# A change to a kernel

A Trainium2 kernel in raw Bass. Each change is traced through the code before it is run; then its result is given, and at the end why.

## The inputs

From the reference program:

~~~python
kernel_name = 'mk_gps_d2_gnn_r32_6c3144'
~~~

The reference program's inputs, by name, type and shape:

~~~text
x: float32 [3125, 256]
src: int32 [50000]
dst: int32 [50000]
edge_weight: float32 [50000]
L0_gnn_Ws: float32 [4, 256, 64]
L0_gnn_bs: float32 [4, 64]
L0_gnn_aw: float32 [4, 129]
L0_gnn_ab: float32 [4]
L0_mix_W_qkv: float32 [256, 768]
L0_mix_b_qkv: float32 [768]
L0_mix_W_out: float32 [256, 256]
L0_mix_b_out: float32 [256]
L0_ffn_gate_w: float32 [256, 16]
L0_ffn_gate_b: float32 [16]
L0_ffn_w1: float32 [16, 256, 512]
L0_ffn_b1: float32 [16, 512]
L0_ffn_w2: float32 [16, 512, 256]
L0_ffn_b2: float32 [16, 256]
L0_ffn_gamma: float32 [256]
L0_ffn_beta: float32 [256]
L1_gnn_W: float32 [256, 256]
L1_gnn_att_src: float32 [4, 64]
L1_gnn_att_dst: float32 [4, 64]
L1_gnn_bias: float32 [256]
L1_mix_w_norm1: float32 [256]
L1_mix_w_qkv: float32 [256, 768]
L1_mix_w_out: float32 [256, 256]
L1_mix_b_out: float32 [256]
L1_mix_w_norm2: float32 [256]
L1_ffn_Wr: float32 [256, 8]
L1_ffn_br: float32 [8]
L1_ffn_W1: float32 [8, 256, 512]
L1_ffn_b1: float32 [8, 512]
L1_ffn_W2: float32 [8, 512, 256]
L1_ffn_b2: float32 [8, 256]
L1_ffn_gamma: float32 [256]
L1_ffn_beta: float32 [256]
~~~

## The kernel

This version passes the check below. Parts that the changes do not touch are left out, as marked.

~~~python
from contextlib import ExitStack
import concourse.bass as bass
from concourse import mybir
F32 = mybir.dt.float32
I32 = mybir.dt.int32
U32 = mybir.dt.uint32
BF16 = mybir.dt.bfloat16
ALU = mybir.AluOpType
ACT = mybir.ActivationFunctionType
AX = mybir.AxisListType.X
P = 128
NN = 3125
# ... lines 13 to 19 left out
EC = -(-NE // P)
ELAST = NE - (P - 1) * EC
EVEN = 112
NARROW = 50
# ... lines 24 to 29 left out
B1 = 32
G1_BINS = -(-NN // B1)
G1_N = (NE + G1_BINS * (P - 1)) // P
# ... lines 33 to 38 left out
assert R1 * TN >= G1_BINS
# ... lines 40 to 64 left out
TOPK = 2
# ... lines 66 to 74 left out
        self.eng, self.sem, self.n, self.off = eng, sem, 0, None
    def done(self, ins):
        ins.then_inc(self.sem, 1)
        self.n += 1
        return ins
    def value(self):
        return self.n if self.off is None else self.off + self.n
    def settle(self):
        self.eng.wait_ge(self.sem, self.value())
# ... lines 84 to 94 left out
def spread(ap, *shape):
    return ap.to_broadcast(list(shape))
# ... lines 97 to 101 left out
def pair_bins(o, low, unit, high, bins, npairs):
    o.done(o.eng.tensor_scalar(high, bins, float(npairs), None, ALU.is_ge))
    o.settle()
    o.done(o.eng.scalar_tensor_tensor(low, high, -float(npairs), bins, ALU.mult, ALU.add))
    o.done(o.eng.tensor_scalar(unit, high, float(PACKED - 1), 1.0, ALU.mult, ALU.add))
    o.settle()
def count_pairs(o, low, unit, packed, junk, first, n):
    o.settle()
    for j in range(n):
        o.done(o.eng.scalar_tensor_tensor(junk[:, j], low, float(first + j), unit, ALU.is_equal, ALU.mult,
                                          accum_out=packed[:, first + j:first + j + 1]))
def rank_bases(o, first, total, prefix, groups, start, one, size, nbins):
# ... lines 114 to 121 left out
    o.done(o.eng.tensor_scalar(first, start, float(size), -1.0, ALU.mult, ALU.add))
# ... lines 123 to 150 left out
def split_index(o, whole, rest, key, size):
# ... lines 152 to 155 left out
    o.done(o.eng.scalar_tensor_tensor(rest, whole, -float(size), key, ALU.mult, ALU.add))
    o.settle()
def sorted_rows(o, row, tile, lane, slot, tiles):
    split_index(o, tile, lane, slot, P)
    o.done(o.eng.scalar_tensor_tensor(row, lane, float(tiles), tile, ALU.mult, ALU.add))
# ... lines 161 to 190 left out
def scatter_records(pool, to, row, record, s_scat, begin, end, s_rows=None, groups=(), stops=()):
# ... lines 192 to 196 left out
        for at, sem, value in stops:
# ... lines 198 to 204 left out
def place_digits(o, row, record, lane, edge, high, low, key, slot, tile):
    v = o.eng
    o.done(v.tensor_copy(slot, row))
    o.done(v.scalar_tensor_tensor(key, record[:, :, 0], float(B1), record[:, :, 1], ALU.mult, ALU.add))
# ... lines 209 to 216 left out
    o.done(v.scalar_tensor_tensor(low, high, -float(DIGIT), key, ALU.mult, ALU.add))
    o.settle()
def number_tiles(o, tiles, iota):
    wide = G1_N + 1
    for n in range(-(-wide // P)):
        at = slice(n * P, min(wide, (n + 1) * P))
        o.done(o.eng.tensor_scalar(tiles[:, at], iota[:, 0:at.stop - at.start], float(n * P - 1), None, ALU.add))
# ... lines 224 to 244 left out
    def sem(self, name):
        self.sems.append(self.nc.alloc_semaphore(f"{self.stage}_{name}"))
        return self.sems[-1]
def stage_project0(nc, a, k):
    with ExitStack() as ctx:
# ... lines 250 to 262 left out
        ones = m.sb("ones", [P, EC])
        iota_g = m.sb("iota_g", [P, G1_N])
        reached = m.sb("reached", [P, G1_N])
        column = m.sb("column", [P, 1])
        wide = m.sb("wide", [P, G0_BINS, NARROW])
        fresh = m.sb("fresh", [P, G0_BINS, NARROW])
        edge = m.sb("edge", [P, G0_BINS])
        bin_of0 = m.sb("bin_of0", [P, EC], BF16)
        bin_of1 = m.sb("bin_of1", [P, EC], BF16)
        packed = m.sb("packed", [P, PAIRS1])
        bin_unit = rest[:].bitcast(BF16)[:, 0:EC]
        record0 = m.sb("record0", [P, EC, 4])
        row0 = m.sb("row0", [P, EC], I32)
        cnt = m.sb("cnt", [P, P])
        prefix = m.sb("prefix", [P, P])
        total = m.sb("total", [P, P])
        groups = m.sb("groups", [P, P])
        start = m.sb("start", [P, P])
        first = m.sb("first", [P, P])
        pad = m.sb("pad", [P, 4 * G0_TILES])
        pad1 = m.sb("pad1", [P, 2 * G1_N])
        spots = m.sb("spots", [P, G0_TILES])
        place = m.sb("place", [P, 3, PLACED0])
        plane = m.sb("plane", [P, 3, G0_TILES])
        away = m.sb("away", [P, 2, P])
        lit = m.sb("lit", [P, 2, P])
        marks2 = m.sb("marks", [P, 2, 2, P])
        apart = m.sb("apart", [P, 2, G0_TILES])
        tile_is2 = m.sb("tile_is", [P, 2, G0_TILES])
        in_wide, in_fresh = wide[:].rearrange("p b c -> p (b c)"), fresh[:].rearrange("p b c -> p (b c)")
        tile_is = [tile_is2[:, 0], tile_is2[:, 1], in_wide[:, 0:G0_TILES], in_fresh[:, 0:G0_TILES]]
        marks = [marks2[:, 0], marks2[:, 1]] + [t[:, G0_TILES:G0_TILES + 2 * P].rearrange("p (n l) -> p n l", n=2) for t in (in_wide, in_fresh)]
        zrow = m.sb("zrow", [P, D])
        st = m.sb("st", [NP, TN, 6])
        mean = m.sb("mean", [NP, TN])
        rstd = m.sb("rstd", [NP, TN])
        tmp = m.sb("tmp", [NP, TN])
        w = m.sb("w", [P, DC, 4 * D])
        wa = m.sb("wa", [P, DC, 2, H])
        wprod = m.sb("wprod", [P, D])
        awb = m.sb("awb", [P, H, 2 * HD + 1])
        bias = m.sb("bias", [NP, 4 * D])
        biasa = m.sb("biasa", [NP, 2, H])
        wout = m.sb("wout", [P, DC, D])
        bout = m.sb("bout", [NP, D])
        xn = m.sb("xn", [NP, D])
        xT = m.sb("xT", [P, DC, NP])
        qk = m.sb("qk", [NP, 2, D])
        qkc = m.sb("qkc", [NP, 2, D])
        sums = m.sb("sums", [NP, 2])
        ksum = m.sb("ksum", [NP, 1])
        k2 = m.sb("k2", [NP, D])
        k4 = m.sb("k4", [NP, D])
        q4 = m.sb("q4", [NP, D])
        qsum = m.sb("qsum", [NP, TN])
        q4sum = m.sb("q4sum", [NP, TN])
        q2 = m.sb("q2", [NP, TN, D])
        v = m.sb("v", [NP, TN, D])
        feat = m.sb("feat", [NP, ROW])
        kv = m.sb("kv", [P, DC, D])
        kvT = m.sb("kvT", [P, DC, D])
        kw = m.sb("kw", [P, DC, D])
        cnorm = m.sb("cnorm", [P, DC])
        qvT = m.sb("qvT", [P, 2, 4, NP])
        part = m.sb("part", [NP, 2, D])
        ps_place = m.ps("ps_place", [P, G0_TILES])
        ps_T = m.ps("ps_T", [P, 4, P])
        ps_rank = ps_T[:, 0:2]
        ps_qk = m.ps("ps_qk", [P, 2 * D])
        ps_vf = m.ps("ps_vf", [P, 2 * D])
        ps_a = m.ps("ps_a", [P, 2, H])
        ps_kv = m.ps("ps_kv", [P, DC, D])
        ps_cn = m.ps("ps_cn", [P, DC, 2])
        ps_mix = m.ps("ps_mix", [P, 2, D])
        ps_plane = [ps_mix[:].rearrange("p j d -> p (j d)")[:, 0:G0_TILES], ps_place]
        turned = [ps_T, ps_vf.rearrange("p (j n) -> p j n", j=4)]
        mixed = [ps_mix, ps_qk.rearrange("p (j d) -> p j d", j=2)]
        s_const = m.sem("const")
        s_none = m.sem("no_edges")
        s_x = m.sem("x")
        s_src = m.sem("edge_sources")
        s_edges = m.sem("edges")
        s_w = m.sem("weights")
# ... lines 346 to 351 stand in the diff
        s_base = m.sem("bases")
        s_col = m.sem("bin_starts")
        s_row = m.sem("bin_starts_turned")
        s_rows = m.sem("rows_known")
        s_place = m.sem("places_known")
        s_mark = m.sem("marks_made")
        s_put = m.sem("columns_placed")
        s_plane = m.sem("planes_kept")
        s_parts = m.sem("plane_parted")
        s_scat = [m.sem(f"scattered{i}") for i in range(2)]
        s_var = m.sem("variance")
        s_std = m.sem("std")
        s_xn = m.sem("normed")
        s_xT = m.sem("xT_made")
        s_xTs = m.sem("xT_kept")
        s_proj = m.sem("projected")
        s_evac = m.sem("projections_kept")
        s_sum = m.sem("qk_summed")
        s_cen = m.sem("negative_means")
        s_sq = m.sem("squared")
        s_k2 = m.sem("k2_ready")
        s_k4 = m.sem("k4_ready")
        s_kv = m.sem("kv_added")
        s_feat = m.sem("feature_row")
        s_tab = m.sem("table_written")
        s_kvd = m.sem("kv_done")
        s_kvs = m.sem("kv_kept")
        s_cn = m.sem("column_norms")
        s_kvT = m.sem("kvT_made")
        s_kvTs = m.sem("kvT_kept")
        s_kw = m.sem("kw_made")
        s_kws = m.sem("kw_kept")
        s_qn = m.sem("q_norm_square")
        s_qr = m.sem("q_norm")
        s_qvT = m.sem("qvT_made")
        s_qvTs = m.sem("qvT_kept")
        s_mix = m.sem("mixed")
        s_mixd = m.sem("mix_kept")
        s_v = m.sem("vector_steps")
        s_a = m.sem("scalar_steps")
        block = ctx.enter_context(nc.Block(no_gpsimd_drain=True))
        @block.sync
        def _(sp):
            sp.wait_ge(s_none, 3)
            for t, s, sem in ((src, a["src"], s_src), (dst, a["dst"], s_edges), (wgt, a["edge_weight"], s_edges)):
                whole_rows = s[0:(P - 1) * EC].rearrange("(p c) -> p c", p=P - 1)
                sp.dma_start(t[0:EVEN, :], whole_rows[0:EVEN, :]).then_inc(sem, 16)
                sp.dma_start(t[EVEN:P - 1, :], whole_rows[EVEN:, :]).then_inc(sem, 16)
                sp.dma_start(t[P - 1:P, 0:ELAST], s[(P - 1) * EC:NE].rearrange("(p c) -> p c", p=1)).then_inc(sem, 16)
            sp.wait_ge(s_list, 1)
            sp.dma_start(k["sorted0"][0:P * G0_TILES, :].rearrange("(p t) f -> p (t f)", p=P), pad[:]).then_inc(s_fill0, 16)
            x_rows = a["x"].rearrange("(p t) d -> p t d", p=NP)
            sp.dma_start(k["x"][0:EVEN], x_rows[0:EVEN]).then_inc(s_x, 16)
            sp.dma_start(k["x"][EVEN:NP], x_rows[EVEN:NP]).then_inc(s_x, 16)
            load_weight(sp, w[:, :, 0:3 * D], a["L0_mix_W_qkv"], s_w)
            for h in range(H):
                load_weight(sp, w[:, :, 3 * D + h * HD:3 * D + (h + 1) * HD], a["L0_gnn_Ws"][h], s_w)
            load_weight(sp, wout[:], a["L0_mix_W_out"], s_w)
            sp.dma_start(bias[:, 0:3 * D], a["L0_mix_b_qkv"].partition_broadcast(NP)).then_inc(s_w, 16)
            sp.dma_start(bias[:, 3 * D:], a["L0_gnn_bs"].rearrange("h o -> (h o)").partition_broadcast(NP)).then_inc(s_w, 16)
            sp.dma_start(bout[:], a["L0_mix_b_out"].partition_broadcast(NP)).then_inc(s_w, 16)
# ... lines 413 to 419 stand in the diff
                         spread(zrow[:].unsqueeze(1), P, X_N, D)).then_inc(s_fill, 16)
            sp.dma_start(k["sorted1"][0:P * G1_N, :].rearrange("(p t) f -> p (t f)", p=P), pad1[:]).then_inc(s_fill, 16)
            sp.sem_inc(s_tab, 16)
            with sp.Fori(0, TN) as t:
                sp.wait_ge(s_feat, t + 1)
                sp.dma_start(k["table"].rearrange("(p t) d -> p t d", p=NP)[:, bass.ds(t, 1), :],
                             feat[:].unsqueeze(1)).then_inc(s_tab, 16)
            sp.wait_ge(s_parts, 1)
            sp.dma_start(k["plane0"], plane[:].rearrange("p f t -> p (f t)")).then_inc(s_fill, 16)
            sp.wait_ge(s_tab, 16 * TN + 16)
            sp.wait_ge(s_fill, 64)
        @block.gpsimd
        def _(pool):
            nc.gpsimd.iota(k["iota"][:], [[1, P]], base=0, channel_multiplier=0,
                           allow_small_or_imprecise_dtypes=True).then_inc(s_const, 1)
            nc.gpsimd.iota(iota_g[:], [[1, G1_N]], base=0, channel_multiplier=0,
                           allow_small_or_imprecise_dtypes=True).then_inc(s_const, 1)
            nc.gpsimd.iota(k["number"][:], [[0, 1]], base=0, channel_multiplier=1,
                           allow_small_or_imprecise_dtypes=True).then_inc(s_const, 1)
            nc.gpsimd.iota(spots[:].rearrange("p (a b) -> p a b", b=SPREAD), [[0, G0_TILES // SPREAD], [1, SPREAD]], base=0,
                           channel_multiplier=NN // P, allow_small_or_imprecise_dtypes=True).then_inc(s_const, 1)
            nc.gpsimd.memset(k["ident"][:], 0.0).then_inc(s_const, 1)
            nc.gpsimd.memset(k["before"][:], 1.0).then_inc(s_const, 1)
            nc.gpsimd.memset(k["one"][:], 1.0).then_inc(s_const, 1)
            nc.gpsimd.iota(k["pairs"][:], [[1, TOPK * TN]], base=X_N * P - NP * TOPK * TN, channel_multiplier=TOPK * TN
                           ).then_inc(s_pad, 1)
            pool.wait_ge(s_const, 7)
            nc.gpsimd.affine_select(out=k["ident"][:], in_=k["ident"][:], compare_op=ALU.not_equal, fill=1.0, base=0,
# ... lines 448 to 454 stand in the diff
            stops += [(PROJECT + PACE * t, s_proj, t + 1) for t in range(TN)]
            stops += [(MIX + MIX_PACE * u, s_mix, 2 * u + 2) for u in range(TN // 2)]
            mine = slice(PLACED_EARLY, PLACED_EARLY + SCATTERS0)
            scatter_records(pool, k["sorted0"], row0[:, mine], record0[:, mine, :], s_scat, 0, SCATTERS0, s_rows,
                            [slice(max(g.start - PLACED_EARLY, 0), g.stop) for g in SLOT_GROUPS], stops)
            scatters_landed(pool, s_scat, SCATTERS0)
        @block.scalar
        def _(act):
            o = Order(act, s_a)
            def mark(n):
                b, c = n % 2, n if n < PLACED_EARLY else SCATTERS0 + n
                if n >= MARKED:
                    act.wait_ge(s_put, n - MARKED + 1)
                o.done(nc.scalar.activation(away[:, b], k["iota"][:], ACT.Abs, bias=place[:, 1, n:n + 1]))
                near = o.value()
                o.done(nc.scalar.activation(apart[:, b], iota_g[:, 0:G0_TILES], ACT.Abs, bias=place[:, 2, n:n + 1]))
                act.wait_ge(s_a, near)
                o.done(nc.scalar.activation(lit[:, b], away[:, b], ACT.Relu, scale=-1.0, bias=k["one"][:, 0:1]))
                lane_lit = o.value()
                act.wait_ge(s_a, lane_lit - 1)
                o.done(nc.scalar.activation(tile_is[n % MARKED], apart[:, b], ACT.Relu, scale=-1.0, bias=k["one"][:, 0:1]))
                act.wait_ge(s_a, lane_lit)
                o.done(nc.scalar.activation(marks[n % MARKED][:, 0], lit[:, b], ACT.Copy, scale=place[:, 0, n:n + 1]))
                o.done(nc.scalar.activation(marks[n % MARKED][:, 1], lit[:, b], ACT.Copy, scale=record0[:, c, 2:3]))
                act.wait_ge(s_a, o.value())
                act.sem_inc(s_mark, 1)
            act.wait_ge(s_place, 1)
            for n in range(PLACED_FIRST):
                if n == PLACED_EARLY:
                    act.wait_ge(s_place, 2)
                mark(n)
                if n == PLACED_EARLY + 10:
                    act.wait_ge(s_var, 1)
                    nc.scalar.activation(rstd[:], rstd[:], ACT.Sqrt, bias=k["eps5"][0:NP, :]).then_inc(s_std, 1)
            def keep_planes():
                act.wait_ge(s_put, PLACED0)
                for n, at in enumerate((0, 2)):
                    o.done(nc.scalar.activation(plane[:, at, :], ps_plane[n], ACT.Copy))
                o.settle()
                act.sem_inc(s_plane, 1)
            def keep_xT(t):
                wait_alone(act, s_xT, t + 1)
                nc.scalar.activation(xT[:], ps_T[:, 0:DC, 0:NP], ACT.Copy).then_inc(s_xTs, 1)
            def step(t, last):
                if not last:
                    keep_xT(t + 1)
                q2t = q2[:, bass.ds(t, 1), :].rearrange("p a d -> p (a d)")
                wait_alone(act, s_evac, t + 1)
                for j in range(2):
                    nc.scalar.activation(qkc[:, j, :], qk[:, j, :], ACT.Copy, accum_out=sums[:, j:j + 1]).then_inc(s_sum, 1)
                if t < TN - 2:
                    mark(PLACED_FIRST + 2 * t)
                elif last:
                    keep_planes()
                wait_alone(act, s_cen, t + 1)
                wait_alone(act, s_kv, t + 1)
                o.done(nc.scalar.activation(q2t, qk[:, 0, :], ACT.Square, bias=sums[:, 0:1], accum_out=qsum[:, bass.ds(t, 1)]))
                o.done(nc.scalar.activation(k2[:], qk[:, 1, :], ACT.Square, bias=sums[:, 1:2], accum_out=ksum[:]))
                o.settle_alone()
                act.sem_inc(s_sq, 1)
                o.done(nc.scalar.activation(q4[:], q2t, ACT.Square, accum_out=q4sum[:, bass.ds(t, 1)]))
                if t < TN - 2:
                    mark(PLACED_FIRST + 2 * t + 1)
                wait_alone(act, s_k2, t + 1)
                nc.scalar.activation(k4[:], k2[:], ACT.Square).then_inc(s_k4, 1)
            keep_xT(0)
            for t in range(TN):
                step(t, t == TN - 1)
            o.settle()
            act.sem_inc(s_sq, 1)
            act.wait_ge(s_kvd, 1)
            nc.scalar.activation(cnorm[:], ps_cn[:, :, 0], ACT.Sqrt).then_inc(s_cn, 1)
            act.wait_ge(s_qn, 1)
            nc.scalar.activation(q4sum[:], q4sum[:], ACT.Sqrt).then_inc(s_qr, 1)
            act.wait_ge(s_kvT, 1)
            nc.scalar.activation(kvT[:].rearrange("p a d -> p (a d)"), ps_T[:].rearrange("p a d -> p (a d)"), ACT.Copy).then_inc(s_kvTs, 1)
            act.wait_ge(s_kw, 1)
            nc.scalar.activation(kw[:], ps_mix[:], ACT.Copy).then_inc(s_kws, 1)
            def keep_qvT(t):
                act.wait_ge(s_qvT, t + 1)
                act.wait_ge(s_mix, max(t, 1))
                nc.scalar.activation(qvT[:, t % 2], turned[t % 2][:, :, 0:NP], ACT.Copy).then_inc(s_qvTs, 1)
            for t in range(TN):
                keep_qvT(t)
        @block.vector
        def _(dve):
            o = Order(dve, s_v)
# ... lines 542 to 559 stand in the diff
            o.settle()
            split_index(o, whole[:], rest[:], key[:], TN)
            o.done(nc.vector.scalar_tensor_tensor(bin_of0[:], whole[:], -NOWHERE, rest[:], ALU.mult, ALU.max))
            o.settle()
            pair_bins(o, bin_of1[:], bin_unit, running[:, 0], bin_of0[:], PAIRS0)
            for b in range(0, PAIRS0, RB):
                count_pairs(o, bin_of1[:], bin_unit, packed, mask, b, min(RB, PAIRS0 - b))
# ... lines 567 to 574 stand in the diff
            o.settle()
            o.done(nc.vector.tensor_copy(edge[:], wide[:, :, 0]))
            dve.wait_ge(s_edges, 96)
            o.done(nc.vector.tensor_copy(record0[:, :, 0], dst[:]))
            o.done(nc.vector.tensor_copy(record0[:, :, 1], whole[:]))
            o.done(nc.vector.tensor_copy(record0[:, :, 2], wgt[:]))
            dve.wait_ge(s_base, 1)
            o.done(nc.vector.tensor_copy(prefix[:, 0:G0_BINS], ps_rank[:, 0, 0:G0_BINS]))
            o.done(nc.vector.tensor_copy(total[:, 0:G0_BINS], ps_rank[:, 1, 0:G0_BINS]))
            o.settle()
            rank_bases(o, first[:, 0:G0_BINS], total[:, 0:G0_BINS], prefix[:, 0:G0_BINS], groups[:, 0:G0_BINS],
                       start[:, 0:G0_BINS], k["one"], G0_SIZE, G0_BINS)
            def slots_of_all_bins(g):
                flat = [t.rearrange("p b c -> p (b c)") for t in (fresh[:], wide[:])]
                ranks = running[:].rearrange("p r c -> p (r c)")[:, 0:G0_BINS * NARROW]
                by_bin = ranks.rearrange("p (b c) -> p b c", b=G0_BINS)
                o.done(nc.vector.tensor_tensor(wide[:, :, 0], edge[:], first[:, 0:G0_BINS], ALU.add))
                o.settle()
                o.done(nc.vector.tensor_tensor_scan(ranks, flat[0], flat[1], 0.0, ALU.mult, ALU.add))
                o.settle()
                o.done(nc.vector.tensor_copy(wide[:, :, 0], edge[:]))
                o.done(nc.vector.tensor_copy(first[:, 0:G0_BINS], by_bin[:, :, NARROW - 1]))
                o.settle()
                o.done(nc.vector.tensor_tensor(wide[:], wide[:], by_bin, ALU.mult))
                o.settle()
                o.done(nc.vector.tensor_reduce(slot[:, g], wide[:].rearrange("p b c -> p c b"), AX, ALU.add))
            for n, g in enumerate(SLOT_GROUPS):
                if n == 0:
                    slots_of_all_bins(g)
                else:
                    with dve.Fori(0, G0_BINS // RB) as b:
                        o.enter(b, 3 * RB)
                        rank_slots_bins(o, slot[:, g], bin_of0[:, g], first, mask[:, :, g], running[:, :, g], ones[:, g], k["iota"], b * RB, RB)
                        o.leave(G0_BINS // RB)
                o.settle()
                sorted_rows(o, running[:, 0, g], whole[:, g], rest[:, g], slot[:, g], G0_TILES)
                nc.vector.tensor_copy(row0[:, g], running[:, 0, g]).then_inc(s_rows, 1)
                at = slice(0, PLACED_EARLY) if n == 0 else slice(PLACED_EARLY, PLACED0)
                placed = at if n == 0 else slice(SCATTERS0 + PLACED_EARLY, EC)
                o.done(nc.vector.scalar_tensor_tensor(place[:, 0, at], record0[:, placed, 0], float(P), record0[:, placed, 1], ALU.mult, ALU.add))
                o.done(nc.vector.tensor_scalar(place[:, 1, at], rest[:, placed], -1.0, None, ALU.mult))
                o.done(nc.vector.tensor_scalar(place[:, 2, at], whole[:, placed], -1.0, None, ALU.mult))
                o.settle()
                o.done(nc.vector.tensor_scalar(place[:, 0, at], place[:, 0, at], 1.0, None, ALU.add))
                o.settle()
                dve.sem_inc(s_place, 1)
            group_bins(o, k["bin0"][:], column, reached, ps_vf, ps_qk, iota_g, G0_BINS, G0_N + 8, s_col, s_row, 0)
            o.done(nc.vector.tensor_copy(key[:], dst[:]))
            o.done(nc.vector.memset(k["record1"][:], 0.0))
            o.done(nc.vector.memset(cnt[:], 0.0))
            o.settle()
            split_index(o, rest[:], whole[:], key[:], G1_BINS)
            o.done(nc.vector.scalar_tensor_tensor(bin_of1[:], rest[:], -NOWHERE, whole[:], ALU.mult, ALU.max))
            o.done(nc.vector.tensor_scalar(slot[:, ELAST:], k["iota"][:, 0:EC - ELAST], float(P), float(P * G1_N + P - 1), ALU.mult, ALU.add))
            o.done(nc.vector.tensor_copy(k["record1"][:, :, 0], src[:]))
            o.done(nc.vector.tensor_copy(k["record1"][:, :, 1], rest[:]))
            dve.wait_ge(s_x, 32)
            for t in range(TN):
                o.done(nc.vector.bn_stats(st[:, t, :], k["x"][:, t, :]))
            turn_stats(o, st, mean[:], rstd[:], tmp[:])
            dve.sem_inc(s_var, 1)
            pair_bins(o, bin_of0[:], bin_unit, running[:, 0], bin_of1[:], PAIRS1)
            for b in range(0, PAIRS1, RB):
                count_pairs(o, bin_of0[:], bin_unit, packed, mask, b, RB)
                dve.sem_inc(s_tally, 1)
            o.settle()
            split_index(o, cnt[:, PAIRS1:2 * PAIRS1], cnt[:, 0:PAIRS1], packed[:], PACKED)
            dve.sem_inc(s_cnt, 1)
            dve.wait_ge(s_std, 1)
            o.done(nc.vector.reciprocal(rstd[:], rstd[:]))
            dve.wait_ge(s_w, 16 * 10)
            for c in range(DC):
                for j in range(2):
                    o.settle()
                    o.done(nc.vector.tensor_tensor(wprod[:].rearrange("p (h o) -> p h o", h=H),
                                                   w[:, c, 3 * D:].rearrange("p (h o) -> p h o", h=H),
                                                   awb[:, :, j * HD:(j + 1) * HD], ALU.mult))
                    o.settle()
                    o.done(nc.vector.tensor_reduce(wa[:, c, j, :], wprod[:].rearrange("p (h o) -> p h o", h=H),
                                                   AX, ALU.add))
# ... lines 655 to 668 left out
            group_bins(o, k["bin1"][:], column, reached, ps_vf, ps_qk, iota_g, G1_BINS, G1_N, s_col, s_row, 1)
            def row_of(t3, t):
                return t3[:, bass.ds(t, 1), :].rearrange("p a d -> p (a d)")
            def slots(t, j, n):
                rank_slots_bins(o, slot[:], bin_of1[:], first, mask, running, ones[:], k["iota"], t * R1 + j, n)
# ... lines 674 to 707 left out
            to, at, has = plane[:, 0, :], plane[:, 1, :], pad[:, 0:G0_TILES]
# ... lines 709 to 711 left out
            split_index(o, pad[:, G0_TILES:2 * G0_TILES], at, to, P)
            o.done(nc.vector.scalar_tensor_tensor(at, at, 1.0, has, ALU.add, ALU.mult))
            o.done(nc.vector.tensor_tensor(to, pad[:, G0_TILES:2 * G0_TILES], spots[:], ALU.subtract))
# ... lines 715 to 721 left out
            for c in range(DC):
                nc.vector.tensor_scalar(kv[:, c, :], ps_kv[:, c, :], cnorm[:, c:c + 1], float(NN) ** -0.5,
# ... lines 724 to 751 left out
        def _(pe):
            mm = nc.tensor.matmul
            pe.wait_ge(s_const, 9)
# ... lines 755 to 799 left out
            turn_starts(nc, pe, start, ps_vf, ps_qk, reached, k["ident"], k["one"], G1_BINS, G1_N, s_col, s_row, 1)
# ... lines 801 to 850 left out
def stage_edges0(nc, a, k):
    with ExitStack() as ctx:
# ... lines 853 to 891 left out
        s_const = m.sem("const_ready")
# ... lines 893 to 913 left out
        s_blank = m.sem("blank_operands")
# ... lines 915 to 958 left out
        def _(dve):
# ... lines 960 to 974 left out
            def weigh(s, q):
# ... lines 976 to 978 left out
                nc.vector.tensor_tensor(r, r, spread(w, P, 2, H, HD), ALU.mult).then_inc(s_wm, 1)
# ... lines 980 to 997 left out
            v.memset(marks[:], 0.0).then_inc(s_blank, 1)
            v.memset(steps[:], 0.0).then_inc(s_blank, 1)
            o.done(v.memset(state[:, RING - 1, :], 0.0))
            o.done(v.memset(same[:, 0:1], 0.0))
            v.memset(rec[:, G0_TILES:, :], -1.0).then_inc(s_const, 1)
            dve.wait_ge(s_bin, 1)
            spread_bins = ps_A[:, 0, 0:GROUPS]
            v.tensor_scalar(pick[:], spread_bins[0:G0_BINS], k["number"][0:G0_BINS, :], None, ALU.is_equal).then_inc(s_pick, 1)
# ... lines 1006 to 1016 left out
            dve.wait_ge(s_const, 1)
# ... lines 1018 to 1032 left out
            for h in range(H):
                nc.vector.tensor_scalar(const[:, :, h], rec[:, 0:G0_TILES, 2], awb[:, h, 2 * HD:], abb[:, h:h + 1],
                                        ALU.mult, ALU.add).then_inc(s_const, 1)
            dve.wait_ge(s_const, 1 + H)
# ... lines 1037 to 1063 left out
        def _(act):
# ... lines 1065 to 1100 left out
            nc.scalar.activation(k["all_sums"], spread(zero[:].unsqueeze(2), P, TN, ROW), ACT.Copy).then_inc(s_clear, 1)
# ... lines 1102 to 1107 left out
        def _(pe):
# ... lines 1109 to 1148 left out
            pe.wait_ge(s_blank, 2)
# ... lines 1150 to 1164 left out
def stage_gate(nc, a, k):
    with ExitStack() as ctx:
# ... lines 1167 to 1179 left out
        which = m.sb("which", [NP, TOPK, TN])
# ... lines 1181 to 1189 left out
        ones = m.sb("ones", [NP, E0 * TOPK * TN])
# ... lines 1191 to 1246 left out
        def _(dve):
# ... lines 1248 to 1251 left out
            def add_sums(u):
                g = group(u)
                o.done(v.tensor_tensor(heads[:, g], heads[:, g], spread(w[:, g].unsqueeze(3), NP, TB, H, HD), ALU.mult))
# ... lines 1255 to 1269 left out
            def keep_logits(u):
# ... lines 1271 to 1273 left out
                o.done(v.tensor_tensor(logit[:, group(u), :], ps_L[u % 2][0:NP], spread(gb[:].unsqueeze(1), NP, TB, E0), ALU.add))
                o.settle()
                dve.sem_inc(s_Lk, 1)
            iota = spread(k["iota"][0:NP, 0:E0].unsqueeze(1), NP, TB, E0)
            def choose(u):
                g = group(u)
                for r in range(TOPK):
                    o.done(v.tensor_reduce(best[:, r, g], logit[:, g], AX, ALU.max))
                    o.settle()
                    o.done(v.tensor_tensor(pick[:, g], logit[:, g], spread(best[:, r, g].unsqueeze(2), NP, TB, E0), ALU.is_equal))
                    o.settle()
                    o.done(v.scalar_tensor_tensor(pick[:, g], pick[:, g], -float(E0), iota, ALU.mult, ALU.add))
# ... lines 1286 to 1288 left out
                    o.done(v.tensor_scalar(which[:, r, g], which[:, r, g], float(E0), None, ALU.add))
                    o.settle()
                    if r + 1 < TOPK:
                        o.done(v.tensor_tensor(pick[:, g], iota, spread(which[:, r, g].unsqueeze(2), NP, TB, E0), ALU.is_equal))
# ... lines 1293 to 1306 left out
            o.done(v.memset(ones[:], 1.0))
# ... lines 1308 to 1314 left out
            o.done(v.tensor_tensor(mask[:], spread(flat.unsqueeze(1), *pairs), spread(k["iota"][0:NP, 0:E0].unsqueeze(2), *pairs),
# ... lines 1316 to 1318 left out
            o.done(v.tensor_tensor_scan(running[:].rearrange("p e n -> p (e n)"), ones[:], mask[:].rearrange("p e n -> p (e n)"), 0.0,
# ... lines 1320 to 1339 left out
            o.done(v.tensor_tensor(running[:], running[:], spread(first[:].unsqueeze(2), *pairs), ALU.add))
# ... lines 1341 to 1375 left out
            nc.tensor.matmul(ps_rank[0:NP, 0, :], k["before"][0:NP, 0:NP], cnt[:], start=True, stop=True)
            nc.tensor.matmul(ps_rank[0:NP, 1, :], k["one"][0:NP, 0:NP], cnt[:], start=True, stop=True).then_inc(s_base, 1)
            turn_starts(nc, pe, start, ps_T[:, 0], ps_T[:, 1], reached, k["ident"], k["one"], E0, X_N + 2, s_col, s_row, 0)
def stage_experts(nc, a, k):
    with ExitStack() as ctx:
# ... lines 1381 to 1520 left out
        def _(dve):
# ... lines 1522 to 1543 left out
            v.scalar_tensor_tensor(placed[:, 0:G1_N], temp[:, 0:G1_N], float(DIGIT), placed[:, 0:G1_N], ALU.mult, ALU.add).then_inc(s_plane, 1)
# ... lines 1545 to 1554 left out
            def step(s, q, i):
# ... lines 1556 to 1560 left out
                if q == 0:
                    part = bass.ds(i * BETA, BETA)
                    nc.vector.tensor_tensor(k["x"][:, :, part], k["x"][:, :, part],
                                            spread(beta[:, part].unsqueeze(1), NP, TN, BETA), ALU.add)
# ... lines 1565 to 1609 left out
def stage_project1(nc, a, k):
    with ExitStack() as ctx:
# ... lines 1612 to 1691 left out
        def _(sp):
# ... lines 1693 to 1704 left out
            extra = B1 * G1_BINS - NN
            sp.dma_start(k["table1"][NN:B1 * G1_BINS, :], zrow[0:extra, :]).then_inc(s_zero, 16)
            sp.dma_start(k["score1"][NN:, :], zrow[0:extra, 0:2 * H]).then_inc(s_zero, 16)
            sp.dma_start(k["table1"][B1 * G1_BINS:, :], zrow[:]).then_inc(s_zero, 16)
# ... lines 1709 to 1798 left out
        def _(dve):
# ... lines 1800 to 1895 left out
            def clear(n):
                size = G1_BINS * (W1 + 1) // 3
# ... lines 1898 to 1911 left out
            def take_plane():
# ... lines 1913 to 1916 left out
                split_index(o, source, lane, placed[:], B1)
# ... lines 1918 to 1936 left out
            v.tensor_copy(leastb[:], spread(least1[:], H, P)).then_inc(s_l, 1)
# ... lines 1938 to 1940 left out
            sb = spread(shift[:].unsqueeze(1), NP, TN, H)
# ... lines 1942 to 2010 left out
def stage_edges1(nc, a, k):
    with ExitStack() as ctx:
# ... lines 2013 to 2020 left out
        PARTS = [slice(0, G1_BINS // 2), slice(G1_BINS // 2, G1_BINS)]
# ... lines 2022 to 2033 left out
        nodes = m.sb("nodes", [P, G1_BINS, 2 * H])
        to = m.sb("to", [P, G1_BINS])
        own = m.sb("own", [P, G1_BINS])
        ownrow = k["q_room"][:, 0:G1_BINS * W1].rearrange("p (k w) -> p k w", k=G1_BINS)
        acc = k["sums1"].rearrange("p (b w) -> p b w", b=G1_BINS)
        at = G1_BINS * (W1 + 1)
# ... lines 2040 to 2045 left out
        turned = m.sb("turned", [G1_BINS, 2, P])
        left = m.sb("left", [P, G1_N])
        pick = left[0:G1_BINS]
# ... lines 2049 to 2056 left out
        hot = m.sb("hot", [P, RING, TG, B1], BF16)
# ... lines 2058 to 2067 left out
        zend = m.sb("zend", [P, 2, G1_BINS])
# ... lines 2069 to 2080 left out
        s_const = m.sem("const_ready")
# ... lines 2082 to 2157 left out
        def _(sp):
            by_lane = k["score1"].rearrange("(n k) c -> n (k c)", n=B1)
            rows_of = k["table1"][0:B1 * G1_BINS, :].rearrange("(n k) d -> n k d", n=B1)
            out_of = k["attended1"].rearrange("(p k) c -> p k c", p=P)
            for h in range(H):
                sp.dma_start(nodes[h * B1:(h + 1) * B1].rearrange("p k c -> p (k c)"), by_lane).then_inc(s_in, 16)
            sp.wait_ge(s_num, TN)
            for h in range(H):
                sp.dma_start(ownrow[h * B1:(h + 1) * B1], rows_of[:, :, h * W1:(h + 1) * W1]).then_inc(s_own, 16)
# ... lines 2167 to 2188 left out
        def _(dve):
# ... lines 2190 to 2193 left out
            def over_heads(j):
                return spread(hot[:, j].unsqueeze(2), P, TG, H, B1)
            def one_hot(i, j):
                v.tensor_tensor(hot[:, j], spread(k["iota"][:, 0:B1].unsqueeze(1), P, TG, B1),
                                spread(rec[:, bass.ds(i * TG, TG), 1:2], P, TG, B1), ALU.is_equal).then_inc(s_hot, 1)
            def mark(i, j, u):
                dve.wait_ge(s_rows[j], 128 * (u + 1 + (j == RING - 1)))
                dve.wait_ge(s_hot, i + 1)
                v.tensor_tensor(by_head(marked[:]), over_heads(j), spread(rows[:, j, :, H * W1:].unsqueeze(3), P, TG, H, B1),
# ... lines 2203 to 2226 left out
            def weigh(i, j):
                dve.wait_ge(s_ex, i + 1)
                v.tensor_tensor(by_head(weight[:]), over_heads(j), spread(ex[:].unsqueeze(3), P, TG, H, B1),
                                ALU.mult).then_inc(s_wt, 1)
            def in_head_column(out, parts):
                shape = [P, TG, SPLIT, H]
                return v.tensor_tensor(out, spread(parts.rearrange("p c t -> p t c").unsqueeze(3), *shape),
                                       spread(headsel[:].unsqueeze(1).unsqueeze(1), *shape), ALU.mult)
# ... lines 2235 to 2285 left out
            for h in range(H):
                o.done(v.memset(headsel[h * B1:(h + 1) * B1, h:h + 1], 1.0))
            v.tensor_copy(identb[:], k["ident"][:]).then_inc(s_const, 1)
            dve.wait_ge(s_in, 16 * H)
            for h in range(H):
                at = slice(h * B1, (h + 1) * B1)
# ... lines 2292 to 2294 left out
            v.tensor_copy(acc[:, :, W1], own[:]).then_inc(s_const, 1)
            dve.wait_ge(s_bin, 1)
            spread_bins = ps_mT[:, 0, 0:G1_N]
            v.tensor_scalar(pick[:], spread_bins[0:G1_BINS], k["number"][0:G1_BINS, :], None, ALU.is_equal).then_inc(s_pick, 1)
# ... lines 2299 to 2316 left out
            def divide(t):
# ... lines 2318 to 2323 left out
                v.tensor_tensor(att.rearrange("p (c h n) -> p c h n", c=DC, h=4), ps_num[:, :, 0:P].rearrange("p c (h n) -> p c h n", h=4),
                                spread(z8[:].unsqueeze(3), *parts), ALU.mult).then_inc(s_att, 1)
# ... lines 2326 to 2333 left out
            def add_gbias(u):
# ... lines 2335 to 2337 left out
                o.done(v.tensor_tensor(xs, xs, spread(gbias.unsqueeze(1), NP, TB, D), ALU.add))
# ... lines 2339 to 2385 left out
            for at, part in enumerate(PARTS):
# ... lines 2387 to 2389 left out
                o.done(v.tensor_tensor(own_part, own_part, spread(own[:, part].unsqueeze(2), P, n, W1), ALU.mult))
# ... lines 2391 to 2400 left out
                v.tensor_tensor(acc[:, part, 0:HD], acc[:, part, 0:HD], spread(w, P, n, HD), ALU.mult).then_inc(s_done, 1)
# ... lines 2402 to 2405 left out
        def _(act):
# ... lines 2407 to 2409 left out
            def keep_sums(i, j):
                _, blocks = nc.values_load_multi_w_load_instructions(
                    k["bin1"][0:1, bass.ds(i * TG, TG)], engines=[mybir.EngineType.Activation], min_val=0, max_val=G1_BINS - 1,
# ... lines 2413 to 2419 left out
            def over_heads(i, q):
                wait_alone(act, s_hot, i + 1)
                nc.scalar.activation(hot4[:, q % 2].rearrange("p t (h n) -> p t h n", h=H), spread(hot[:, q].unsqueeze(2), P, TG, H, B1),
# ... lines 2423 to 2460 left out
            nc.scalar.activation(turned[:], ps_mT[0:G1_BINS, 1, 0:2 * P].rearrange("p (a b) -> p a b", a=2), ACT.Copy).then_inc(s_binTk, 1)
            act.wait_ge(s_const, 2)
# ... lines 2463 to 2474 left out
        def _(pe):
# ... lines 2476 to 2488 left out
            def add_up(i, j):
                wait_alone(pe, s_wt, i + 1)
                for q in range(TG):
                    at = q % HALF * W1
                    for h in range(H):
                        last = mm(sums_of(j)[h * B1:(h + 1) * B1, q // HALF, at:at + W1], weight[:, q, h * B1:(h + 1) * B1],
# ... lines 2495 to 2547 left out
            pe.wait_ge(s_const, 1)
            mm(ps_mT[:, 0, 0:G1_N], k["one"][0:1, :], bins[:], start=True, stop=True).then_inc(s_bin, 1)
            pe.wait_ge(s_const, 2)
            for n, t in enumerate((to, own)):
                last = nc.tensor.transpose(ps_mT[0:G1_BINS, 1, n * P:(n + 1) * P], t[:], k["ident"][:])
# ... lines 2553 to 2560 left out
def stage_ffn1(nc, a, k, out):
    with ExitStack() as ctx:
# ... lines 2563 to 2566 left out
        CAP = float(-(-NN * 5 // (4 * E1)))
# ... lines 2568 to 2586 left out
        which = m.sb("which", [1, TOPK])
# ... lines 2588 to 2755 left out
        def _(dve):
# ... lines 2757 to 2809 left out
            o.done(v.tensor_scalar(pick[:], route[:], float(NN), CAP, ALU.mult, ALU.max))
# ... lines 2811 to 2817 left out
            for r in range(TOPK):
# ... lines 2819 to 2822 left out
                o.done(v.scalar_tensor_tensor(pick[:], pick[:], -float(E1), iota, ALU.mult, ALU.add))
# ... lines 2824 to 2826 left out
                o.done(v.tensor_scalar(which[:, r:r + 1], which[:, r:r + 1], float(E1), None, ALU.add))
# ... lines 2828 to 2864 left out
            for u in range(NB):
                o.done(v.tensor_tensor(rows[:, group(u), :], rows[:, group(u), :], spread(b2[:].unsqueeze(1), NP, TB, D), ALU.add))
                o.done(v.tensor_tensor(x[:, group(u), :], x[:, group(u), :], spread(beta[:].unsqueeze(1), NP, TB, D), ALU.add))
# ... lines 2868 to 2953 left out
def build(nc, a, out):
    with ExitStack() as ctx:
# ... lines 2956 to 2960 left out
        k = {
# ... lines 2962 to 2964 left out
            "number": keep("number", [P, 1]),
# ... lines 2966 to 2984 left out
            "table1": dram("table1", [B1 * G1_BINS + P, ROW1]),
            "plane0": dram("plane0", [P, 3 * G0_TILES]),
            "plane1": dram("plane1", [P, G1_N]),
            "score1": dram("score1", [B1 * G1_BINS, 2 * H]),
            "attended1": dram("attended1", [H * B1 * G1_BINS, HD]),
# ... lines 2990 to 2992 left out
        with ExitStack() as late:
# ... lines 2994 to 3004 left out
            for name, shape in (("wout_p1", [P, DC, D]), ("bout_p1", [NP, D]), ("n2", [NP, D]), ("gbias", [NP, D]), ("kvz", [P, DC, P + 4]),
                                ("q_room", [P, G1_BINS * W1]), ("room", [P, TOPK * TN * D]), ("rec", [P, G1_N + 8, 2]), ("plane", [P, 2, G1_N])):
                k[name] = late.enter_context(nc.sbuf_tensor(name, shape, F32))[:]
            k["qT"] = k["q_room"][:, 0:TN * DC * NP].rearrange("p (t c n) -> p t c n", t=TN, c=DC)
            k["sums1"] = k["room"][:, 0:G1_BINS * (W1 + 1)]
# ... lines 3010 to 3035 left out
~~~

## The check

Each version is built for the chip and then run in the instruction-level simulator with its race detector on. The run must end, and the outputs must be finite and agree with the reference within bounds. A version can fail by a data race, a semaphore race, a deadlock, NaN or inf, wrong values, a read of memory that it has not written, or a refusal by the build. The simulator fills memory that was never written with NaN and refuses most reads of bytes that still belong to an earlier tile.

## Change 1, to the kernel above

~~~diff
--- before.py
+++ after.py
@@ -346,6 +346,7 @@
         s_pad = m.sem("pad_tile")
         s_list = m.sem("empty_lists")
         s_fill0 = m.sem("first_list_filled")
+        s_blank = m.sem("blanks_made")
         s_fill = m.sem("filled")
         s_cnt = m.sem("counted")
         s_tally = m.sem("five_blocks_counted")
@@ -413,7 +414,7 @@
             sp.dma_start(awb[:].rearrange("p h o -> p (h o)"),
                          a["L0_gnn_aw"].rearrange("h o -> (h o)").partition_broadcast(P)).then_inc(s_w, 16)
             sp.wait_ge(s_pad, 2)
-            sp.wait_ge(s_list, 2)
+            sp.wait_ge(s_blank, 6)
             sp.dma_start(k["expert_out"][X_N * P:, :].rearrange("(p t) d -> p t d", t=P - NP),
                          spread(zrow[0:TOPK * TN].unsqueeze(1), TOPK * TN, P - NP, D)).then_inc(s_fill, 16)
             sp.dma_start(k["expert_in"][0:X_N * P, :].rearrange("(t p) d -> p t d", p=P),
@@ -448,7 +449,16 @@
                                     pattern=[[-1, P]], channel_multiplier=1).then_inc(s_const, 1)
             nc.gpsimd.affine_select(out=k["before"][:], in_=k["before"][:], compare_op=ALU.is_ge, fill=0.0, base=-1,
                                     pattern=[[1, P]], channel_multiplier=-1).then_inc(s_const, 1)
+            nc.gpsimd.memset(fresh[:], 1.0).then_inc(s_blank, 1)
+            nc.gpsimd.memset(record0[:], 0.0).then_inc(s_blank, 1)
+            nc.gpsimd.memset(ones[:], 1.0).then_inc(s_blank, 1)
             nc.gpsimd.memset(zrow[:], 0.0).then_inc(s_pad, 1)
+            nc.gpsimd.memset(pad1[:], -1.0).then_inc(s_blank, 1)
+            pool.wait_ge(s_blank, 4)
+            nc.gpsimd.tensor_copy(pad1[:].rearrange("p (t f) -> p t f", f=2)[:, :, 0], spread(k["number"][:], P, G1_N)).then_inc(s_blank, 1)
+            pool.wait_ge(s_blank, 5)
+            nc.gpsimd.tensor_scalar(pad1[:].rearrange("p (t f) -> p t f", f=2)[:, :, 0], pad1[:].rearrange("p (t f) -> p t f", f=2)[:, :, 0],
+                                    float(B1 * G1_BINS), None, ALU.add).then_inc(s_blank, 1)
             pool.wait_ge(s_fill0, 16)
             stops = [(COUNT + 2 * COUNT_PACE * g, s_tally, g + 1) for g in range(PAIRS1 // RB)]
             stops += [(COUNTED, s_base, 2)]
@@ -542,18 +552,12 @@
             for t in (src, dst, wgt):
                 nc.vector.memset(t[:, ELAST:], -1).then_inc(s_none, 1)
             o.done(nc.vector.memset(pad[:], 0.0))
-            o.done(nc.vector.memset(pad1[:], float(B1 * G1_BINS)))
             dve.wait_ge(s_const, 9)
             o.settle()
             o.done(nc.vector.tensor_copy(pad[:].rearrange("p (t f) -> p t f", f=4)[:, :, 0], spots[:]))
-            o.done(nc.vector.tensor_scalar(pad1[:], pad1[:], k["number"][:], None, ALU.add))
-            o.settle()
-            for tile, fields in ((pad, 4), (pad1, 2)):
-                nc.vector.memset(tile[:].rearrange("p (t f) -> p t f", f=fields)[:, :, 1:2], -1.0).then_inc(s_list, 1)
+            o.settle()
+            nc.vector.memset(pad[:].rearrange("p (t f) -> p t f", f=4)[:, :, 1:2], -1.0).then_inc(s_list, 1)
             o.done(nc.vector.memset(k["eps5"][:], LN_EPS))
-            o.done(nc.vector.memset(ones[:], 1.0))
-            o.done(nc.vector.memset(record0[:], 0.0))
-            dve.wait_ge(s_const, 9)
             o.done(nc.vector.tensor_scalar(slot[:, ELAST:], k["iota"][:, 0:EC - ELAST], float(P), float(P * G0_TILES + P - 1), ALU.mult, ALU.add))
             dve.wait_ge(s_src, 48)
             o.done(nc.vector.tensor_copy(key[:], src[:]))
@@ -567,8 +571,7 @@
             o.settle()
             split_index(o, cnt[:, PAIRS0:2 * PAIRS0], cnt[:, 0:PAIRS0], packed[:, 0:PAIRS0], PACKED)
             dve.sem_inc(s_cnt, 1)
-            o.done(nc.vector.memset(fresh[:], 1.0))
-            o.settle()
+            dve.wait_ge(s_blank, 3)
             o.done(nc.vector.memset(fresh[:, :, 0:1], 0.0))
             o.done(nc.vector.tensor_tensor(wide[:], spread(bin_of0[:, 0:NARROW].unsqueeze(1), P, G0_BINS, NARROW),
                                            spread(k["iota"][:, 0:G0_BINS].unsqueeze(2), P, G0_BINS, NARROW), ALU.is_equal))
~~~

### Trace

1. The diff, hunk by hunk.
 - Hunk 1: a new semaphore `s_blank = m.sem("blanks_made")` in `stage_project0`.
 - Hunk 2: `sp` waits `s_blank` 6 in place of `s_list` 2, ahead of the fills of `expert_out`, `expert_in` and `sorted1`.
 - Hunk 3: Pool now writes `fresh`, `record0`, `ones` and `pad1`. It has four memsets, a `tensor_copy` and a `tensor_scalar`, six increments of `s_blank` and two own waits.
 - Hunk 4: Vector loses the `pad1` memset, add and field write, the memsets of `ones` and `record0`, and one repeated `s_const` wait. `s_list` gets one increment, from `pad`.
 - Hunk 5: Vector's `fresh` memset and its settle become `dve.wait_ge(s_blank, 3)`.

2. Counting `s_blank` on Pool: `fresh` gives 1, `record0` 2, `ones` 3. The `zrow` memset goes to `s_pad`, not `s_blank`. `pad1` memset gives 4, `tensor_copy` 5, `tensor_scalar` 6. All six come from one engine. The waits are 4 and 5 on Pool, 3 on Vector and 6 on `sp`. The total reaches 6, so no wait asks too much. Can a 3 be met by `pad1` while `ones` is still being written? The Trainium skill (GPSIMD Engine Reference) says that an instruction completes only once all eight cores are done, and the TensorE page calls GPSIMD a per-Q7 strict FIFO. Each core therefore finishes its share of `ones` before its share of `pad1`, so `pad1` cannot complete earlier than `ones`. The value 3 means exactly `fresh`, `record0` and `ones`.

3. Values in `pad1`. Before: all elements 3136 (B1 = 32, G1_BINS = ceil(3125/32) = 98), plus `number`, then field 1 set to -1. Now: everything -1, field 0 overwritten by `number` (0 to 127), then 3136 added. Partition 0 gives 3136 and partition 127 gives 3263, with field 1 at -1 in each pair. The result is the same, and every number is exact in fp32. The view `rearrange("p (t f) -> p t f", f=2)[:, :, 0]` is [128, G1_N] with step 2, and the source `spread(k["number"][:], P, G1_N)` is a [P, 1] column broadcast to that same shape. Shapes agree.

4. Ordering inside Pool over `pad1`. `tensor_copy` overwrites bytes of the memset: `pool.wait_ge(s_blank, 4)` stands between. `tensor_scalar` reads and rewrites what the copy wrote: `pool.wait_ge(s_blank, 5)` stands between. The source `k["number"]` is written by Pool's own `iota`, one of the seven increments ahead of `pool.wait_ge(s_const, 7)`. Those seven are `iota`, `iota_g`, `number`, `spots`, `ident`, `before` and `one`; the two `affine_select`s come after the wait and bring 9. So `number` is complete. All operands are fp32 SBUF tiles, no PSUM is touched, and `tensor_copy` is an operation the GPSIMD page lists. `tensor_scalar` with an immediate and one add is plain elementwise work within each core's own partitions. No operand breaks a printed rule.

5. Does the `sorted1` DMA see a finished `pad1`? `sp.wait_ge(s_blank, 6)` needs the `tensor_scalar` to have completed, and Pool waited for 4 before it, so the -1 fields have landed too. `zrow`, read by the two fills before it, is covered by `sp.wait_ge(s_pad, 2)`: `pairs` gives 1 and the `zrow` memset 2. That wait is unchanged. `s_fill` still gets 16 from each of `expert_out`, `expert_in`, `sorted1` and `plane0`, 64 in all, as the final wait asks.

6. `pad` and `s_list`. Vector order: memset of `pad`, wait `s_const` 9, `o.settle()`, copy of `spots` into field 0, `o.settle()`, memset of field 1 with the single increment. `sp.wait_ge(s_list, 1)` precedes the `sorted0` DMA. When it passes, the field 1 memset is done, and the field 0 copy was settled before that memset was issued. The old wait for 2 on `s_list` is replaced; no printed line in this stage still asks for 2.

7. Is the second `s_const` wait needed for `slot[:, ELAST:]`, which reads `k["iota"]`? The first `dve.wait_ge(s_const, 9)` stays above on the same engine and nothing clears the semaphore between. It closes. `eps5` is read by ScalarE only after `s_var`, after many later settles on Vector.

8. `fresh`. Vector writes `fresh[:, :, 0:1]` right after `dve.wait_ge(s_blank, 3)`, so Pool's 1.0 is in place and the 0.0 is not overwritten later. Did the removed `o.settle()` also protect something else? The neighbours are `split_index` into `cnt`, which ends in `o.settle()`, and the `wide` write, which reads `bin_of0` and `iota`. `bin_of0` was settled right after it was written, before `pair_bins`. `wide` has no earlier access in the printed lines. The next reader of `fresh` and `wide` is the scan, after the `o.settle()` that precedes the `edge` copy. Nothing is lost.

9. ScalarE aliases `fresh` through `in_fresh` in `tile_is[3]` and `marks[3]`. Its first write, at n = 3, follows `act.wait_ge(s_place, 1)`. Vector raises that after `slots_of_all_bins`, itself after the `s_blank` wait. Pool's memset, Vector's scan and ScalarE's write are thus a chain.

10. `record0`. Vector writes fields 0, 1 and 2 after `s_edges` 96, well below the `s_blank` wait, so Pool's zeroing cannot land on top of them. Field 3 keeps Pool's 0.0, so the scatter reads no unwritten bytes. ScalarE's `record0[:, c, 2:3]` is behind `s_place`, and Pool's own scatter is after `s_rows`, hence after Vector's writes.

11. `ones`. Is there a reader before the wait? Between the old memset and the new wait, Vector runs `split_index`, `pair_bins` and `count_pairs`. The bodies printed for the last two, and every argument list there, take no `ones`. The first printed use is `ones[:, g]` in `rank_slots_bins` for n = 1, after the wait. The later `ones[:]` in `slots` follows too. Some PE lines are left out; no printed line there takes `ones`, `fresh` or `record0` early.

12. Cycles. Pool waits on `s_fill0` only after all six `s_blank` increments. `s_fill0` needs `sp`, which needs `s_none` 3 and `s_list` 1 from Vector, which needs `s_const` 9 from Pool; all these stand before the blanks. Vector's new wait needs three Pool memsets that wait on nothing outside Pool. `sp`'s wait for 6 depends only on Pool. The graph has no loop. A Vector two-port lock can delay Pool but is released at each instruction's end.

13. Bookkeeping. `Order` counts in `done` and `value`, so fewer Vector steps shift all settles together, and the loop offset is passed through `o.enter`. One more semaphore is added, with the name `blanks_made`, distinct from `blank_operands` of another stage. The bodies of `m` and its clearing are left out, but the semaphore goes through the same `self.sems` list, and the last `s_blank` increment is waited on by `sp`. No SBUF is added.

14. Weighing. No fault was found. The riskiest new access is Vector's partial overwrite of `fresh`, with `record0` and `ones` carried on the same count; `dve.wait_ge(s_blank, 3)` closes it, since Pool's first three increments belong to just these tiles. The in-place add on `pad1` is closed by `pool.wait_ge(s_blank, 5)` and its DMA by the wait for 6. The forecast is that the version passes.

Verdict before the run: it passes the check (chance of passing: 95 in 100).

### Result

The version passed the check. It also gave the right result on a Trainium2 chip.

## Why change 1 passed

A near version failed with a semaphore race:

~~~text
SemaphoreRace: Pool (I-124) increments semaphore 109:p0_empty_lists from 1 to 2 and is not ordered after SP (I-63)'s wait for it >= 1, which can be met by DVE (I-2582) (incremented it to 1) and also by this update: on hardware the wait may pass after either.
~~~

From that version to this one:

~~~diff
--- before.py
+++ after.py
@@ -415,5 +415,5 @@
                          a["L0_gnn_aw"].rearrange("h o -> (h o)").partition_broadcast(P)).then_inc(s_w, 16)
             sp.wait_ge(s_pad, 2)
-            sp.wait_ge(s_list, 2)
+            sp.wait_ge(s_blank, 6)
             sp.dma_start(k["expert_out"][X_N * P:, :].rearrange("(p t) d -> p t d", t=P - NP),
                          spread(zrow[0:TOPK * TN].unsqueeze(1), TOPK * TN, P - NP, D)).then_inc(s_fill, 16)
@@ -459,5 +459,5 @@
             pool.wait_ge(s_blank, 5)
             nc.gpsimd.tensor_scalar(pad1[:].rearrange("p (t f) -> p t f", f=2)[:, :, 0], pad1[:].rearrange("p (t f) -> p t f", f=2)[:, :, 0],
-                                    float(B1 * G1_BINS), None, ALU.add).then_inc(s_list, 1)
+                                    float(B1 * G1_BINS), None, ALU.add).then_inc(s_blank, 1)
             pool.wait_ge(s_fill0, 16)
             stops = [(COUNT + 2 * COUNT_PACE * g, s_tally, g + 1) for g in range(PAIRS1 // RB)]
~~~

The split of `pad` and `pad1` between two engines could most easily have broken `sp.wait_ge(s_list, 1)`, which guards the `sorted0` DMA of `pad`. In this version `s_list` has one increment, on Vector's field 1 memset of `pad`, so only that memset can meet the wait. Pool's `tensor_scalar` on `pad1` ends with `.then_inc(s_blank, 1)`, and SP waits for it with `sp.wait_ge(s_blank, 6)`.

The near version put Pool's increment on `s_list` and kept `sp.wait_ge(s_list, 2)`. Nothing ordered Pool's update after SP's wait for 1 or after Vector's increment. If Pool came first, SP could send `pad` before its -1.0 fields were written. The message names this pair, Pool (I-124) against DVE (I-2582), both on `p0_empty_lists`, and says that on hardware SP's wait for 1 may pass after either.

In the kernel before the change both `s_list` increments came from Vector, `pad` first and then `pad1`. The Trainium skill calls Vector's queue strict FIFO, so the value 1 meant `pad` there. Moving `pad1` to Pool removed that order, and a separate semaphore replaces it. The near version on a chip: not run.

The trace in hindsight. The forecast was right. Steps 2 and 6 decide it: all six `s_blank` increments are Pool's, and `s_list` keeps "the single increment". The trace never asked what a second producer on `s_list` would do, and step 14 ranks `fresh` as the riskiest access instead.

Step 8 is false in "The next reader of `fresh` and `wide` is the scan": the next reader of `wide` is `nc.vector.tensor_copy(edge[:], wide[:, :, 0])`. The `o.settle()` before it covers it.

Step 9's "at n = 3" rests on `MARKED`, whose value is left out. Steps 11 and 13 rest partly on left-out bodies. The pass settles, for this check, the legality of Pool's strided `tensor_copy` and `tensor_scalar`, and the chip gave the right result too.

To carry over. When one of two writers sharing a semaphore moves to another engine, check every lower-valued wait on it: the old value may have named one writer only because both increments came from one in-order queue.
